# Starting the first chunk's masks during the projection phase, with an early transpose, store and reload of its destination scores

A Trainium2 kernel in raw Bass, reviewed for correctness before it was run.

## The reference

~~~python
import numpy as np
import jax
import jax.numpy as jnp
def _softmax(x, axis=-1):
    return jax.nn.softmax(x, axis=axis)
def _gelu(x):
    return jax.nn.gelu(x, approximate=True)
def _silu(x):
    return jax.nn.silu(x)
def _sigmoid(x):
    return jax.nn.sigmoid(x)
def _layernorm(x, axis=-1, eps=1e-05):
    m = jnp.mean(x, axis=axis, keepdims=True)
    v = jnp.var(x, axis=axis, keepdims=True)
    return (x - m) / jnp.sqrt(v + eps)
def _scatter_add(tgt, idx, src, axis=0):
    return tgt.at[idx].add(src)
def _segment_sum(src, seg, n):
    return jax.ops.segment_sum(src, seg, n)
kernel_name = 'mk_adj_resnorm_d1_adj_r2_269e8a'
def setup_inputs(seed: int=0):
    np.random.seed(seed)
    _w = jnp.asarray
    def _rec_inputs():
        import jax
        import jax.numpy as jnp
        _gk = jax.random.key(seed)
        x = -9.806e-05 + 1 * jax.random.normal(jax.random.fold_in(_gk, 1), (8192, 128), jnp.float32)
        _a = jax.random.bernoulli(jax.random.fold_in(_gk, 2), 0.000976562, (8192, 8192))
        _a = jnp.logical_or(_a, jnp.swapaxes(_a, -1, -2))
        _a = jnp.logical_or(_a, jnp.eye(8192, dtype=bool))
        _af = _a.astype(jnp.float32)
        adj = _af
        return (x, adj)
    x, adj = _rec_inputs()
    def _L0_gnn_setup():
        import jax, jax.numpy as jnp
        import numpy as np
        N, F_IN, HEADS, F_OUT = (2048, 128, 4, 32)
        DENSITY = 0.05
        key = jax.random.key(seed)
        k_x, k_adj, k_w, k_as, k_ad, k_b = jax.random.split(key, 6)
        x = jax.random.normal(k_x, (N, F_IN), dtype=jnp.float32)
        adj = (jax.random.uniform(k_adj, (N, N)) < DENSITY).astype(jnp.float32)
        adj = jnp.maximum(adj, jnp.eye(N, dtype=jnp.float32))
        weight = jax.random.normal(k_w, (HEADS * F_OUT, F_IN), dtype=jnp.float32) * 0.1
        att_src = jax.random.normal(k_as, (1, HEADS, F_OUT), dtype=jnp.float32) * 0.1
        att_dst = jax.random.normal(k_ad, (1, HEADS, F_OUT), dtype=jnp.float32) * 0.1
        bias = jax.random.normal(k_b, (HEADS * F_OUT,), dtype=jnp.float32) * 0.1
        return {'x': x, 'adj_matrix': adj, 'weight': weight, 'att_src': att_src, 'att_dst': att_dst, 'bias': bias}
    _L0_gnn_all = _L0_gnn_setup()
    _L0_gnn_in = {k: v for k, v in _L0_gnn_all.items() if k in ('weight', 'att_src', 'att_dst', 'bias')}
    del _L0_gnn_all
    return {'x': x, 'adj': adj, 'L0_gnn_weight': _L0_gnn_in['weight'], 'L0_gnn_att_src': _L0_gnn_in['att_src'], 'L0_gnn_att_dst': _L0_gnn_in['att_dst'], 'L0_gnn_bias': _L0_gnn_in['bias']}
def reference(x, adj, L0_gnn_weight, L0_gnn_att_src, L0_gnn_att_dst, L0_gnn_bias):
    import jax
    import jax.numpy as jnp
    def _L0_gnn_ref(x, adj_matrix, weight, att_src, att_dst, bias):
        import jax, jax.numpy as jnp
        import numpy as np
        N, F_IN, HEADS, F_OUT = (2048, 128, 4, 32)
        DENSITY = 0.05
        n = x.shape[0]
        heads = att_src.shape[1]
        f_out = weight.shape[0] // heads
        h_prime = (x @ weight.T).reshape(n, heads, f_out)
        alpha_src = jnp.sum(h_prime * att_src, axis=-1)
        alpha_dst = jnp.sum(h_prime * att_dst, axis=-1)
        C = alpha_src[None, :, :] + alpha_dst[:, None, :]
        adj_t = adj_matrix.T[..., None]
        tau = adj_t * jnp.exp(jnp.maximum(0.2 * C, C))
        tau_sum = jnp.sum(tau, axis=1, keepdims=True)
        att_weights = tau / tau_sum
        z = jnp.einsum('mnh,nhf->mhf', adj_t * att_weights, h_prime)
        return z.reshape(n, heads * f_out) + bias
    x = _layernorm(x + _L0_gnn_ref(x, adj, L0_gnn_weight, L0_gnn_att_src, L0_gnn_att_dst, L0_gnn_bias), axis=-1)
    return x
_drawn_inputs = setup_inputs
def setup_inputs(seed=0):
    import zlib
    import numpy as np
    out = dict(_drawn_inputs(seed))
    spreads = {}
    factors = {}
    for name, (base, spread) in spreads.items():
        noise = np.random.default_rng([zlib.crc32(name.encode()), seed]).standard_normal(out[name].shape)
        drawn = base * np.exp(spread * noise) if base else spread * noise
        out[name] = jnp.asarray(drawn.astype(out[name].dtype))
    for name, factor in factors.items():
        out[name] = (out[name] * factor).astype(out[name].dtype)
    return out
~~~

## The kernel before

This version passed the check below.

~~~python
from contextlib import ExitStack
import concourse.bass as bass
from concourse import mybir
P = 128
F32 = mybir.dt.float32
FP16 = mybir.dt.float16
FP8 = mybir.dt.float8e4
U16 = mybir.dt.uint16
ALU = mybir.AluOpType
ACT = mybir.ActivationFunctionType
AX_X = mybir.AxisListType.X
EPS = 1e-5
SLOPE = 0.2
LO = 2.0 ** 11
HI_SCALE = 2.0 ** 8
STEEP = 2.0 ** 64
def gat_kernel(nc, x, xT, adj, weight, weightT, att_src, att_dst, bias, out):
    N, F = x.shape
    H, FO = att_src.shape[1], att_src.shape[2]
    assert F == P and H * FO == P and H == 4
    NT = N // P
    G = 4
    NG = NT // G
    MB = 4
    MC = MB * P
    NCH = N // MC
    W = FO + 1
    VA = 4 * W
    VQ = 2 * W
    RING = 4
    UNIT = 2
    AU = 4
    UPC = NG // UNIT
    SPLIT = 2
    EXTRA = (1, 3, 6, 9, 12, 14)
    XB = 8
    NXB = NT // XB
    NQ = 8
    QT = NT // NQ
    GPQ = NG // NQ
    assert 2 * QT * H * W == MB * H * VA and GPQ == 2 and UNIT == 2
    scratch = nc.dram_tensor("dst_scores_dram", (NT, H, P), F32, kind="Internal").ap()
    with ExitStack() as ctx:
        def sb(name, shape, dt):
            return ctx.enter_context(nc.sbuf_tensor(name, shape, dt))
        def sem(name):
            return ctx.enter_context(nc.semaphore(name))
        passed = {name: sem(f"passed_{name}") for name in ("act", "dve", "pe")}
        psum = ctx.enter_context(nc.psum_tensor("psum", [P, 2 * MB, 512], F32))
        vals_am_raw = sb("vals_am", [P, NT * H * VA // 2], F32)
        vals_am = vals_am_raw[:].bitcast(FP16).rearrange("p (t h w) -> p t h w", t=NT, h=H)
        xt_sb = vals_am_raw[:, 0:N]
        feat = vals_am_raw[:, NT * H * VA // 4:NT * H * VA // 4 + NT * F].rearrange(
            "p (t h f) -> p t h f", t=NT, h=H)
        vals_a = sb("vals_a", [P, NT, H, VQ], FP16)
        masks_raw = sb("masks_raw", [P, RING * H * G * MC // 4], F32)
        masks = masks_raw[:].bitcast(FP8).rearrange("p (r h t m) -> p r h t m", r=RING, h=H, t=G)
        masks16 = masks_raw[:].bitcast(U16).rearrange("p (r h x) -> p r h x", r=RING, h=H)
        adj8 = sb("adj8", [P, AU, UNIT, G, MC], FP8)
        adj16 = adj8[:].rearrange("p a u t m -> p a u (t m)").bitcast(U16)
        drow = sb("drow", [P, 2, MB, H, P], F32)
        x_res = sb("x_res", [P, 2, MB, F], F32)
        stage_raw = sb("stage_raw", [P, MB * H * VA], F32)
        parts = stage_raw[:].rearrange("p (g s k w) -> p g s k w", g=MB * H, s=2, k=2)
        q_tmp = sb("q_tmp", [P, 2 * QT * H * W], F32)
        comb = q_tmp[:, 0:MB * H * VA // 2]
        tot = q_tmp[:, MB * H * VA // 2:MB * H * (VA // 2 + W)].rearrange(
            "p (x w) -> p x w", w=W)
        y_raw = sb("y", [P, QT * H * W], F32)
        hi_tmp = y_raw[:].rearrange("p (x w) -> p x w", w=W)
        y = y_raw[:, 0:MB * F].rearrange("p (j f) -> p j f", j=MB)
        y_out = y_raw[:, MB * F:2 * MB * F].rearrange("p (j f) -> p j f", j=MB)
        w_nat = sb("w_nat", [P, F], F32)
        w_ext = sb("w_ext", [P, F + 2 * H], F32)
        att_col = sb("att_col", [P, 2], F32)
        head_rows = sb("head_rows", [P, H], F32)
        att_diag = sb("att_diag", [P, 2, H], F32)
        bias_b = sb("bias_b", [P, F], F32)
        ident = sb("ident", [P, P], F32)
        s_col = sb("s_col", [P, NT, H], F32)
        d_col = sb("d_col", [P, NT, H], F32)
        d_tr = sb("d_tr", [P, 2, P], F32)
        s_max1 = sb("s_max1", [P, H], F32)
        s_max = sb("s_max", [P, H], F32)
        s_neg = sb("s_neg", [P, NT, H], F32)
        s_steep = sb("s_steep", [P, NT, H], F32)
        s_shift = sb("s_shift", [P, NT, H], F32)
        d_shift = sb("d_shift", [P, NT, H], F32)
        p_exp = sb("p_exp", [P, NT, H], F32)
        q_exp = sb("q_exp", [P, NT, H], F32)
        ab_arg = sb("ab_arg", [P, NT, H, 2], F32)
        ab = sb("ab", [P, NT, H, 2, 2], F32)
        den_inv = sb("den_inv", [P, MB * H, 1], F32)
        bn = sb("bn", [P, MB, 6], F32)
        mv = sb("mv", [P, MB, 2], F32)
        rstd = sb("rstd", [P, MB, 1], F32)
        half = sb("half", [P, MB, 1], F32)
        warm = sb("warm", [P, 1], F32)
        minus_lo = sb("minus_lo", [P, 1, 1], F32)
        params_loaded = sem("params_loaded")
        att_loaded = sem("att_loaded")
        att_ready = sem("att_ready")
        xt_loaded = [sem(f"xt_loaded{i}") for i in range(NXB)]
        ident_zeroed = sem("ident_zeroed")
        ident_ready = sem("ident_ready")
        bias_loaded = sem("bias_loaded")
        att_proj = sem("att_proj")
        w_ext_ready = sem("w_ext_ready")
        projected = sem("projected")
        feat_copied = sem("feat_copied")
        scores_copied = sem("scores_copied")
        d_transposed = sem("d_transposed")
        d_tr_ready = sem("d_tr_ready")
        d_stored = sem("d_stored")
        dve_step = sem("dve_step")
        max1_ready = sem("max1_ready")
        max_ready = sem("max_ready")
        exp_args = sem("exp_args")
        exps_ready = sem("exps_ready")
        exps_scaled = sem("exps_scaled")
        p_products = sem("p_products")
        q_products = sem("q_products")
        p_his = sem("p_his")
        q_his = sem("q_his")
        p_los = sem("p_los")
        q_los = sem("q_los")
        hi_scaled = sem("hi_scaled")
        vals_ready = sem("vals_ready")
        drow_loaded = [sem(f"drow_loaded{i}") for i in range(2)]
        xres_loaded = [sem(f"xres_loaded{i}") for i in range(2)]
        adj_loaded = [sem(f"adj_loaded{i}") for i in range(AU)]
        slot_free = sem("slot_free")
        act_masks = sem("act_masks")
        dve_masks = sem("dve_masks")
        masks_ready = sem("masks_ready")
        block_done = sem("block_done")
        block_free = sem("block_free")
        pool_step = sem("pool_step")
        den_ready = sem("den_ready")
        den_inverted = sem("den_inverted")
        y_ready = sem("y_ready")
        var_ready = sem("var_ready")
        rstd_ready = sem("rstd_ready")
        bn_done = sem("bn_done")
        mv_ready = sem("mv_ready")
        out_ready = sem("out_ready")
        out_stored = sem("out_stored")
        xT_b = xT.rearrange("f (b n) -> b f n", b=NXB)
        adj_u = adj.rearrange("(u t p) m -> u p t m", u=UPC, t=UNIT * G)
        x_c = x.rearrange("(c j p) f -> c p j f", c=NCH, j=MB)
        out_c = out.rearrange("(c j p) f -> c p j f", c=NCH, j=MB)
        drow_c = scratch.rearrange("(c j) h p -> c (j h p)", c=NCH)
        def half_of(tmp, q):
            return tmp[:, q % 2 * QT * H * W:(q % 2 + 1) * QT * H * W]
        def part_views(q):
            tiles = slice(q * QT, (q + 1) * QT)
            return (vals_am[:, tiles].rearrange("p t h w -> p (t h) w"),
                    vals_a[:, tiles].rearrange("p t h w -> p (t h) w"),
                    half_of(stage_raw, q).rearrange("p (x w) -> p x w", w=W),
                    half_of(q_tmp, q).rearrange("p (x w) -> p x w", w=W))
        def times_head_factor(engine, tmp, h, e, tiles, done):
            ev = e[:, tiles].rearrange("p t h -> p (t h)").unsqueeze(2)
            tv = tmp.rearrange("p (x w) -> p x w", w=W)
            engine.tensor_tensor(tv[:, :, 0:FO], h[:, tiles].rearrange("p t h f -> p (t h) f"),
                                 ev.to_broadcast([P, QT * H, FO]), ALU.mult).then_inc(done, 1)
            engine.tensor_copy(tv[:, :, FO:W], ev).then_inc(done, 1)
        block = ctx.enter_context(nc.Block())
        @block.sync
        def _(sp):
            for k, att in enumerate((att_src, att_dst)):
                sp.dma_start(att_col[:, k:k + 1], att.rearrange("a h f -> (h f) a")).then_inc(att_loaded, 16)
            sp.dma_start(w_nat[:], weight).then_inc(params_loaded, 16)
            sp.dma_start(w_ext[:, 0:F], weightT).then_inc(params_loaded, 16)
            for b in range(NXB):
                sp.dma_start(xt_sb[:, b * XB * P:(b + 1) * XB * P], xT_b[b]).then_inc(xt_loaded[b], 16)
            sp.dma_start(bias_b[:], bias.rearrange("(a f) -> a f", a=1).to_broadcast([P, F])).then_inc(
                bias_loaded, 16)
            sp.wait_ge(d_tr_ready, 1)
            sp.dma_start(scratch.rearrange("(k t) h p -> (t h) k p", k=2), d_tr[:]).then_inc(d_stored, 16)
            sp.wait_ge(d_stored, 16)
            def load_scores(c, k):
                sp.dma_start(drow[:, k].rearrange("p j h m -> p (j h m)"),
                             drow_c[bass.ds(c, 1), :].to_broadcast([P, MB * H * P])).then_inc(drow_loaded[k], 16)
            def load_x(c, k):
                sp.dma_start(x_res[:, k], x_c[bass.ds(c, 1)].rearrange("a p j f -> p (a j) f")).then_inc(
                    xres_loaded[k], 16)
            def store_chunk(c):
                sp.wait_ge(out_ready, c + 1)
                sp.dma_start(out_c[bass.ds(c, 1)].rearrange("a p j f -> p (a j) f"), y_out).then_inc(
                    out_stored, 16)
            for k in range(2):
                load_scores(k, k)
                load_x(k, k)
            with sp.Fori(0, NCH // 2 - 1) as i:
                for k in range(2):
                    sp.wait_ge(act_masks, NG * (2 * i + k + 1))
                    sp.wait_ge(dve_masks, NG * (2 * i + k + 1))
                    load_scores(2 * i + k + 2, k)
                    store_chunk(2 * i + k)
                    load_x(2 * i + k + 2, k)
            store_chunk(NCH - 2)
            store_chunk(NCH - 1)
            sp.wait_ge(out_stored, 16 * NCH)
        @block.gpsimd
        def _(pool):
            nc.gpsimd.memset(ident[:], 0.0).then_inc(ident_zeroed, 1)
            pool.wait_ge(ident_zeroed, 1)
            nc.gpsimd.affine_select(out=ident[:], in_=ident[:], compare_op=ALU.not_equal, fill=1.0, base=0,
                                    pattern=[[-1, P]], channel_multiplier=1).then_inc(ident_ready, 1)
            nc.gpsimd.memset(minus_lo[:], -LO)
            nc.gpsimd.memset(half[:], -0.5).then_inc(pool_step, 1)
            pool.wait_ge(pool_step, 1)
            def load_adj(u):
                if u >= AU:
                    pool.wait_ge(slot_free, RING + UNIT * (u - AU + 1))
                pool.dma_start(adj8[:, u % AU].rearrange("p u t m -> p (u t) m"),
                               adj_u[u % UPC][:, :, (u // UPC) * MC:(u // UPC + 1) * MC]).then_inc(
                                   adj_loaded[u % AU], 16)
            STEPS = 6
            def combine(c):
                n = 1 + STEPS * c
                pool.wait_ge(block_free, MB * (c + 2))
                sums = stage_raw[:].rearrange("p (x w) -> p x w", w=W)
                abv = ab[:, c * MB:(c + 1) * MB].rearrange("p j h s k -> p (j h s k)").unsqueeze(2)
                nc.gpsimd.tensor_tensor(sums, sums, abv.to_broadcast([P, 4 * MB * H, W]), ALU.mult).then_inc(
                    pool_step, 1)
                pool.wait_ge(pool_step, n + 1)
                hl = stage_raw[:].rearrange("p (x k w) -> p x k w", k=2, w=W)
                nc.gpsimd.tensor_tensor(comb.rearrange("p (x w) -> p x w", w=W), hl[:, :, 0], hl[:, :, 1],
                                        ALU.add).then_inc(pool_step, 1)
                pool.wait_ge(pool_step, n + 2)
            def total(c):
                c2 = comb.rearrange("p (x s w) -> p x s w", s=2, w=W)
                nc.gpsimd.tensor_tensor(tot, c2[:, :, 0], c2[:, :, 1], ALU.add).then_inc(den_ready, 1)
            def residual(c):
                n = 3 + STEPS * c
                k = c % 2
                pool.wait_ge(xres_loaded[k], 16 * (c // 2 + 1))
                xv = x_res[:, k]
                nc.gpsimd.tensor_tensor(xv, xv, bias_b[:].unsqueeze(1).to_broadcast([P, MB, F]), ALU.add).then_inc(
                    pool_step, 1)
                pool.wait_ge(den_inverted, c + 1)
                yv = y.rearrange("p j (h f) -> p (j h) f", h=H)
                nc.gpsimd.tensor_tensor(yv, tot[:, :, 0:FO], den_inv[:].to_broadcast([P, MB * H, FO]),
                                        ALU.mult).then_inc(pool_step, 1)
                pool.wait_ge(pool_step, n + 2)
                nc.gpsimd.tensor_tensor(y, y, xv, ALU.add).then_inc(y_ready, 1)
            def inverse_std(c, n):
                pool.wait_ge(mv_ready, c + 1)
                nc.gpsimd.tensor_scalar(rstd[:], mv[:, :, 1:2], EPS, None, ALU.add).then_inc(pool_step, 1)
                pool.wait_ge(pool_step, n + 1)
                nc.gpsimd.tensor_tensor(rstd[:], rstd[:], half[:], ALU.pow).then_inc(rstd_ready, 1)
            def normalise(c):
                n = 6 + STEPS * c
                inverse_std(c, n - 1)
                nc.gpsimd.tensor_tensor(y, y, mv[:, :, 0:1].to_broadcast([P, MB, F]), ALU.subtract).then_inc(
                    pool_step, 1)
                pool.wait_ge(pool_step, n + 1)
                pool.wait_ge(rstd_ready, c + 1)
                if c:
                    pool.wait_ge(out_stored, 16 * c)
                nc.gpsimd.tensor_tensor(y_out, y, rstd[:].to_broadcast([P, MB, F]), ALU.mult).then_inc(
                    out_ready, 1)
            def chunk(c):
                for u in range(UPC):
                    if c:
                        load_adj(c * UPC + u)
                    if c and u == 3:
                        combine(c - 1)
                        total(c - 1)
                    if c and u == 4:
                        residual(c - 1)
                    if c and u == 6:
                        normalise(c - 1)
            for u in range(AU):
                load_adj(u)
            pool.wait_ge(max1_ready, 1)
            nc.gpsimd.partition_all_reduce(s_max[:], s_max1[:], P, bass.bass_isa.ReduceOp.max).then_inc(max_ready, 1)
            def products(q):
                if q >= 2:
                    for read in (p_his, q_his, p_los, q_los):
                        pool.wait_ge(read, q - 1)
                tiles = slice(q * QT, (q + 1) * QT)
                if q >= 1:
                    pool.wait_ge(p_products, 2 * q)
                    times_head_factor(nc.gpsimd, half_of(stage_raw, q), feat, p_exp, tiles, p_products)
                times_head_factor(nc.gpsimd, half_of(q_tmp, q), feat, q_exp, tiles, q_products)
            def q_low(q):
                _, vq, _, qt = part_views(q)
                pool.wait_ge(q_los, q)
                pool.wait_ge(q_his, q + 1)
                nc.gpsimd.tensor_tensor(hi_tmp, vq[:, :, 0:W], minus_lo[:].to_broadcast([P, QT * H, W]),
                                        ALU.mult).then_inc(hi_scaled, 1)
                pool.wait_ge(hi_scaled, q)
                pool.wait_ge(q_products, 2 * (q + 1))
                nc.gpsimd.tensor_tensor(vq[:, :, W:2 * W], hi_tmp, qt, ALU.add).then_inc(q_los, 1)
            pool.wait_ge(exps_scaled, 1)
            for q in range(NQ + 1):
                if q < NQ:
                    products(q)
                if AU <= q < NQ:
                    load_adj(q)
                if q >= 2:
                    q_low(q - 1)
            pool.wait_ge(q_los, NQ)
            pool.wait_ge(bias_loaded, 16)
            for c in range(NCH):
                chunk(c)
            inverse_std(NCH - 1, 1 + STEPS * (NCH - 1))
        @block.scalar
        def _(act):
            def copy_features(batches):
                for b in batches:
                    act.wait_ge(projected, b + 1)
                    src = psum[:, MB * (b % 2):MB * (b % 2 + 1), 0:2 * (F + 2 * H)].rearrange(
                        "p a (t f) -> p a t f", t=2)[:, :, :, 0:F]
                    dst = feat[:, b * XB:(b + 1) * XB].rearrange("p (a t) h f -> p a t (h f)", t=2)
                    nc.scalar.activation(dst, src, ACT.Copy).then_inc(feat_copied, 1)
            def exponentials():
                act.wait_ge(exp_args, 1)
                nc.scalar.activation(p_exp[:], s_shift[:], ACT.Exp)
                nc.scalar.activation(q_exp[:], s_shift[:], ACT.Exp, scale=SLOPE)
                nc.scalar.activation(ab[:, :, :, :, 0], ab_arg[:], ACT.Exp).then_inc(exps_ready, 1)
            def high_parts(q):
                va, vq, pt, qt = part_views(q)
                act.wait_ge(p_products, 2 * (q + 1))
                act.wait_ge(q_products, 2 * (q + 1))
                nc.scalar.activation(va[:, :, 0:W], pt, ACT.Copy, scale=1.0 / LO).then_inc(p_his, 1)
                nc.scalar.activation(vq[:, :, 0:W], qt, ACT.Copy, scale=1.0 / LO).then_inc(q_his, 1)
            def compare(c, k, g):
                act.wait_ge(slot_free, NG * c + g + 1)
                act.sem_inc(passed["act"], 1)
                heads = [(h, t) for h in range(SPLIT) for t in range(G)] + [(SPLIT, 0)] * (g in EXTRA)
                for h, t in heads:
                    n = g * G + t
                    last = nc.scalar.activation(
                        masks[:, g % RING, h, t, :].rearrange("p (j m) -> p j m", j=MB), drow[:, k, :, h, :],
                        ACT.Sigmoid, scale=STEEP, bias=s_steep[:, n, h:h + 1], saturate=False)
                last.then_inc(act_masks, 1)
            def copy_out(c, first=False):
                for j in range(MB):
                    if j < MB - 1:
                        act.wait_ge(block_done, (MB - 1) * c + j + 1)
                    else:
                        act.wait_ge(slot_free, RING + NG * (c + 1))
                    if j == 0 and not first:
                        act.wait_ge(den_ready, c)
                    nc.scalar.activation(
                        stage_raw[:, j * H * VA:(j + 1) * H * VA].rearrange("p (a w) -> p a w", a=2),
                        psum[:, 2 * j:2 * j + 2, 0:2 * VA], ACT.Copy).then_inc(block_free, 1)
            def chunk(c, k, loads, tail):
                act.wait_ge(drow_loaded[k], 16 * loads)
                for g in range(NG):
                    compare(c, k, g)
                    if g == (1 if tail == "first" else 2) and tail:
                        copy_out(c - 1, first=tail == "first")
            copy_features(range(NXB))
            exponentials()
            nc.scalar.activation(warm[:], s_shift[:, 0, 0:1], ACT.Sigmoid)
            high_parts(0)
            act.wait_ge(drow_loaded[0], 16)
            for g in range(NG):
                compare(0, 0, g)
                if g % GPQ == 1 and g + 1 < NG:
                    high_parts(g // GPQ + 1)
            chunk(1, 1, 1, "first")
            with act.Fori(1, NCH // 2) as i:
                chunk(2 * i, 0, i + 1, True)
                chunk(2 * i + 1, 1, i + 1, True)
            copy_out(NCH - 1)
        @block.vector
        def _(dve):
            steps = [0]
            def link(ins):
                steps[0] += 1
                ins.then_inc(dve_step, 1)
                dve.wait_ge(dve_step, steps[0])
            link(nc.vector.memset(head_rows[:], 0.0))
            for h in range(H):
                link(nc.vector.memset(head_rows[h * FO:(h + 1) * FO, h:h + 1], 1.0))
            dve.wait_ge(att_loaded, 32)
            nc.vector.tensor_tensor(att_diag[:], att_col[:].unsqueeze(2).to_broadcast([P, 2, H]),
                                    head_rows[:].unsqueeze(1).to_broadcast([P, 2, H]), ALU.mult).then_inc(
                                        att_ready, 1)
            dve.wait_ge(params_loaded, 32)
            dve.wait_ge(att_proj, 1)
            nc.vector.tensor_copy(w_ext[:, F:F + 2 * H], psum[:, 6, 0:2 * H]).then_inc(w_ext_ready, 1)
            for b in range(NXB):
                dve.wait_ge(feat_copied, b + 1)
                src = psum[:, MB * (b % 2):MB * (b % 2 + 1), 0:2 * (F + 2 * H)].rearrange(
                    "p a (t f) -> p a t f", t=2)
                for k, col in enumerate((s_col, d_col)):
                    dst = col[:, b * XB:(b + 1) * XB].rearrange("p (a t) h -> p a t h", t=2)
                    last = nc.vector.tensor_copy(dst, src[:, :, :, F + k * H:F + (k + 1) * H])
                last.then_inc(scores_copied, 1)
            dve.wait_ge(scores_copied, NXB)
            nc.vector.tensor_reduce(s_max1[:], s_col[:].rearrange("p t h -> p h t"), AX_X, ALU.max).then_inc(
                max1_ready, 1)
            nc.vector.tensor_scalar(s_neg[:], s_col[:], -1.0, None, ALU.mult)
            link(nc.vector.tensor_scalar(s_steep[:], s_col[:], STEEP, None, ALU.mult))
            dve.wait_ge(d_transposed, 1)
            nc.vector.tensor_copy(d_tr[:], psum[:, 0, 0:2 * P].rearrange("p (k m) -> p k m", k=2)).then_inc(
                d_tr_ready, 1)
            dve.wait_ge(max_ready, 1)
            sm = s_max[:].unsqueeze(1).to_broadcast([P, NT, H])
            nc.vector.tensor_tensor(s_shift[:], s_col[:], sm, ALU.subtract)
            link(nc.vector.tensor_tensor(d_shift[:], d_col[:], sm, ALU.add))
            nc.vector.tensor_scalar(ab_arg[:, :, :, 0], d_shift[:], 1.0 - SLOPE, 0.0, ALU.mult, ALU.min)
            nc.vector.tensor_scalar(ab_arg[:, :, :, 1], d_shift[:], SLOPE - 1.0, 0.0, ALU.mult, ALU.min).then_inc(
                exp_args, 1)
            dve.wait_ge(exps_ready, 1)
            nc.vector.tensor_scalar(q_exp[:], q_exp[:], HI_SCALE * LO, None, ALU.mult).then_inc(exps_scaled, 1)
            link(nc.vector.tensor_scalar(p_exp[:], p_exp[:], HI_SCALE * LO, None, ALU.mult))
            nc.vector.tensor_scalar(ab[:, :, :, :, 1], ab[:, :, :, :, 0], 1.0 / LO, None, ALU.mult)
            def low_parts(q):
                va, vq, pt, qt = part_views(q)
                work = [(pt, va, p_products, p_his, p_los)] + [(qt, vq, q_products, q_his, q_los)] * (q == 0)
                for tmp, v, made, his, los in work:
                    dve.wait_ge(made, 2 * (q + 1))
                    dve.wait_ge(his, q + 1)
                    nc.vector.scalar_tensor_tensor(out=v[:, :, W:2 * W], in0=v[:, :, 0:W], scalar=-LO, in1=tmp,
                                                   op0=ALU.mult, op1=ALU.add).then_inc(los, 1)
            def minus_q(q):
                va, vq, _, _ = part_views(q)
                dve.wait_ge(p_los, q + 1)
                dve.wait_ge(q_los, q + 1)
                nc.vector.tensor_scalar(va[:, :, VQ:VA], vq, -1.0, None, ALU.mult).then_inc(vals_ready, 1)
            def masks_of(c, k, g):
                r = g % RING
                dve.wait_ge(slot_free, NG * c + g + 1)
                dve.sem_inc(passed["dve"], 1)
                for h in range(SPLIT, H):
                    for t in range(int(h == SPLIT and g in EXTRA), G):
                        n = g * G + t
                        last = nc.vector.tensor_scalar(
                            masks[:, r, h, t, :].rearrange("p (j m) -> p j m", j=MB), drow[:, k, :, h, :],
                            s_neg[:, n, h:h + 1], None, ALU.is_gt, saturate=False)
                last.then_inc(dve_masks, 1)
            def and_adj(c, g):
                r = g % RING
                u = g // UNIT
                dve.wait_ge(adj_loaded[u % AU], 16 * ((UPC // AU) * c + u // AU + 1))
                for lo, hi, done in ((0, SPLIT, act_masks), (SPLIT, H, dve_masks)):
                    dve.wait_ge(done, NG * c + g + 1)
                    m = masks16[:, r, lo:hi]
                    a = adj16[:, u % AU, g % UNIT].unsqueeze(1).to_broadcast([P, hi - lo, G * MC // 2])
                    nc.vector.tensor_tensor(m, m, a, ALU.bitwise_and).then_inc(masks_ready, 1)
            def invert(c):
                dve.wait_ge(den_ready, c + 1)
                nc.vector.reciprocal(den_inv[:], tot[:, :, FO:W]).then_inc(den_inverted, 1)
            def stats(c):
                dve.wait_ge(y_ready, c + 1)
                for j in range(MB):
                    last = nc.vector.bn_stats(bn[:, j], y[:, j])
                last.then_inc(bn_done, 1)
                dve.wait_ge(bn_done, c + 1)
                dve.sem_inc(passed["dve"], 1)
                for j in range(MB):
                    last = nc.vector.bn_aggr(mv[:, j], bn[:, j])
                last.then_inc(mv_ready, 1)
            def chunk(c, k, loads, tail):
                dve.wait_ge(drow_loaded[k], 16 * loads)
                for g in range(NG):
                    masks_of(c, k, g)
                    and_adj(c, g)
                    if tail and g == 7:
                        invert(c - 1)
                    if tail and g == 9:
                        stats(c - 1)
            times_head_factor(nc.vector, half_of(stage_raw, 0), feat, p_exp, slice(0, QT), p_products)
            low_parts(0)
            minus_q(0)
            dve.wait_ge(drow_loaded[0], 16)
            for g in range(NG):
                masks_of(0, 0, g)
                if g and g % GPQ == 0:
                    low_parts(g // GPQ)
                    minus_q(g // GPQ)
                and_adj(0, g)
            chunk(1, 1, 1, True)
            with dve.Fori(1, NCH // 2) as i:
                chunk(2 * i, 0, i + 1, True)
                chunk(2 * i + 1, 1, i + 1, True)
            e = NCH - 1
            last_sums = stage_raw[:].rearrange("p (j x k w) -> p j x k w", j=MB, k=2, w=W)
            cj = q_tmp[:, 0:2 * H * W].rearrange("p (x w) -> p x w", w=W)
            c2 = q_tmp[:, 0:2 * H * W].rearrange("p (x s w) -> p x s w", s=2, w=W)
            tj = tot[:, 0:H]
            dve.wait_ge(xres_loaded[e % 2], 16 * NCH // 2)
            dve.wait_ge(y_ready, e)
            dve.wait_ge(out_stored, 16 * e)
            link(nc.vector.tensor_tensor(x_res[:, e % 2], x_res[:, e % 2],
                                         bias_b[:].unsqueeze(1).to_broadcast([P, MB, F]), ALU.add))
            for j in range(MB):
                dve.wait_ge(block_free, MB * NCH + j + 1)
                abj = ab[:, MB * e + j].rearrange("p h s k -> p (h s) k")[:, :, 0:1]
                link(nc.vector.scalar_tensor_tensor(out=cj, in0=last_sums[:, j, :, 1], scalar=1.0 / LO,
                                                    in1=last_sums[:, j, :, 0], op0=ALU.mult, op1=ALU.add))
                link(nc.vector.tensor_tensor(cj, cj, abj.to_broadcast([P, 2 * H, W]), ALU.mult))
                link(nc.vector.tensor_tensor(tj, c2[:, :, 0], c2[:, :, 1], ALU.add))
                link(nc.vector.reciprocal(den_inv[:, 0:H], tj[:, :, FO:W]))
                link(nc.vector.tensor_tensor(y[:, j].rearrange("p (h f) -> p h f", h=H), tj[:, :, 0:FO],
                                             den_inv[:, 0:H].to_broadcast([P, H, FO]), ALU.mult))
                link(nc.vector.tensor_tensor(y[:, j], y[:, j], x_res[:, e % 2, j], ALU.add))
                link(nc.vector.bn_stats(bn[:, j], y[:, j]))
                last = nc.vector.bn_aggr(mv[:, j], bn[:, j])
            last.then_inc(mv_ready, 1)
            dve.wait_ge(mv_ready, NCH)
            dve.wait_ge(rstd_ready, NCH)
            for j in range(MB):
                last = nc.vector.tensor_scalar(y_out[:, j], y[:, j], mv[:, j, 0:1], rstd[:, j],
                                               ALU.subtract, ALU.mult)
            last.then_inc(out_ready, 1)
        @block.tensor
        def _(pe):
            pe.sem_inc(slot_free, RING)
            pe.wait_ge(params_loaded, 32)
            pe.wait_ge(att_ready, 1)
            nc.tensor.matmul(psum[:, 6, 0:2 * H], w_nat[:], att_diag[:].rearrange("p k h -> p (k h)"), start=True, stop=True).then_inc(
                att_proj, 1)
            pe.wait_ge(w_ext_ready, 1)
            for b in range(NXB):
                pe.wait_ge(xt_loaded[b], 16)
                if b >= 2:
                    pe.wait_ge(feat_copied, b - 1)
                    pe.wait_ge(scores_copied, b - 1)
                for i in range(XB):
                    n = b * XB + i
                    o = (i % 2) * (F + 2 * H)
                    last = nc.tensor.matmul(psum[:, MB * (b % 2) + i // 2, o:o + F + 2 * H],
                                            xt_sb[:, n * P:(n + 1) * P], w_ext[:], start=True, stop=True,
                                            skip_group_check=True)
                last.then_inc(projected, 1)
            pe.wait_ge(ident_ready, 1)
            pe.wait_ge(scores_copied, NXB)
            for k in range(2):
                last = nc.tensor.matmul(psum[:, 0, k * P:(k + 1) * P],
                                        d_col[:, k * NT // 2:(k + 1) * NT // 2].rearrange("p t h -> p (t h)"),
                                        ident[:], start=True, stop=True, skip_group_check=True)
            last.then_inc(d_transposed, 1)
            pe.wait_ge(d_tr_ready, 1)
            pe.sem_inc(block_free, MB)
            with pe.Fori(0, NCH) as c:
                for g in range(NG):
                    r = g % RING
                    pe.wait_ge(masks_ready, 2 * (NG * c + g + 1))
                    pe.sem_inc(passed["pe"], 1)
                    if g % GPQ == 0:
                        pe.wait_ge(vals_ready, g // GPQ + 1)
                    for j in range(MB):
                        if g == 0:
                            pe.wait_ge(block_free, MB * c + j + 1)
                            pe.sem_inc(passed["pe"], 1)
                        js = slice(j * P, (j + 1) * P)
                        for t in range(G):
                            n = g * G + t
                            first, final = n == 0, n == NT - 1
                            for h in range(H):
                                o = (h % 2) * VA
                                nc.tensor.matmul(psum[:, 2 * j + h // 2, o:o + VA], masks[:, r, h, t, js],
                                                 vals_am[:, n, h, :], start=first and h % 2 == 0, stop=False,
                                                 skip_group_check=True)
                            for a in range(2):
                                o = psum[:, 2 * j + a, 0:2 * VA].rearrange("p (h w) -> p h w", h=2)[:, :, VQ:VA]
                                last = nc.tensor.matmul(o, adj8[:, g // UNIT % AU, g % UNIT, t, js], vals_a[:, n, 2 * a:2 * a + 2, :],
                                                        start=False, stop=final, skip_group_check=True)
                        if g == NG - 1 and j < MB - 1:
                            last.then_inc(block_done, 1)
                    last.then_inc(slot_free, 1)
    return nc
_INS = ['x', 'xT', 'adj', 'L0_gnn_weight', 'weightT', 'L0_gnn_att_src', 'L0_gnn_att_dst', 'L0_gnn_bias']
def kernel(**inputs):
    import numpy as _np
    import concourse.bacc as _bacc
    from concourse import mybir as _mybir
    from concourse.bass_utils import run_bass_kernel_spmd as _run
    laid = {k: _np.asarray(v) for k, v in inputs.items()}
    laid['xT'] = laid['x'].T
    laid['weightT'] = laid['L0_gnn_weight'].T
    nc = _bacc.Bacc("TRN2", target_bir_lowering=False, num_devices=1)
    arrays, args = {}, []
    for name in _INS:
        a = _np.ascontiguousarray(laid[name])
        arrays[f"in_{name}_dram"] = a
        args.append(nc.dram_tensor(f"in_{name}_dram", a.shape, _mybir.dt.from_np(a.dtype), kind="ExternalInput").ap())
    out = nc.dram_tensor("out_dram", laid['x'].shape, _mybir.dt.float32, kind="ExternalOutput").ap()
    gat_kernel(nc, *args, out)
    r = _run(nc, [arrays], core_ids=[0])
    return r.results[0]["out_dram"]
~~~

## The change

The kernel's first adjacency group no longer waits for every score to be projected, transposed and written to DRAM. After the first projection batch the tensor engine transposes the destination scores of tiles 0 to 3, and a small DRAM round trip broadcasts them into `drow[:, 0]`. VectorE then builds all four heads of group 0's masks, heads 0 to 2 after its last three score copies and head 3 after `exp_args`. ScalarE drops its share of group 0, signals it with a bare increment, and brings its high-part conversions forward. Adjacency loads are held until the last `xT` batch has landed, so the projection inputs get the DMA engines first.

~~~diff
--- before.py
+++ after.py
@@ -39,8 +39,9 @@
     QT = NT // NQ
     GPQ = NG // NQ
     assert 2 * QT * H * W == MB * H * VA and GPQ == 2 and UNIT == 2
     scratch = nc.dram_tensor("dst_scores_dram", (NT, H, P), F32, kind="Internal").ap()
+    first_scores = nc.dram_tensor("first_dst_scores_dram", (MB * H, P), F32, kind="Internal").ap()
     with ExitStack() as ctx:
         def sb(name, shape, dt):
             return ctx.enter_context(nc.sbuf_tensor(name, shape, dt))
         def sem(name):
@@ -79,8 +80,9 @@
         ident = sb("ident", [P, P], F32)
         s_col = sb("s_col", [P, NT, H], F32)
         d_col = sb("d_col", [P, NT, H], F32)
         d_tr = sb("d_tr", [P, 2, P], F32)
+        d_tr_first = sb("d_tr_first", [MB * H, P], F32)
         s_max1 = sb("s_max1", [P, H], F32)
         s_max = sb("s_max", [P, H], F32)
         s_neg = sb("s_neg", [P, NT, H], F32)
         s_steep = sb("s_steep", [P, NT, H], F32)
@@ -111,12 +113,16 @@
         scores_copied = sem("scores_copied")
         d_transposed = sem("d_transposed")
         d_tr_ready = sem("d_tr_ready")
         d_stored = sem("d_stored")
+        first_transposed = sem("first_transposed")
+        first_ready = sem("first_ready")
+        first_stored = sem("first_stored")
         dve_step = sem("dve_step")
         max1_ready = sem("max1_ready")
         max_ready = sem("max_ready")
         exp_args = sem("exp_args")
+        first_thresholds = sem("first_thresholds")
         exps_ready = sem("exps_ready")
         exps_scaled = sem("exps_scaled")
         p_products = sem("p_products")
         q_products = sem("q_products")
@@ -170,10 +176,19 @@
             for k, att in enumerate((att_src, att_dst)):
                 sp.dma_start(att_col[:, k:k + 1], att.rearrange("a h f -> (h f) a")).then_inc(att_loaded, 16)
             sp.dma_start(w_nat[:], weight).then_inc(params_loaded, 16)
             sp.dma_start(w_ext[:, 0:F], weightT).then_inc(params_loaded, 16)
-            for b in range(NXB):
-                sp.dma_start(xt_sb[:, b * XB * P:(b + 1) * XB * P], xT_b[b]).then_inc(xt_loaded[b], 16)
+            def load_xt(batches):
+                for b in batches:
+                    sp.dma_start(xt_sb[:, b * XB * P:(b + 1) * XB * P], xT_b[b]).then_inc(xt_loaded[b], 16)
+            load_xt(range(NXB - 2))
+            sp.wait_ge(first_ready, 1)
+            sp.dma_start(first_scores, d_tr_first[:]).then_inc(first_stored, 16)
+            load_xt(range(NXB - 2, NXB))
+            sp.wait_ge(first_stored, 16)
+            sp.dma_start(drow[:, 0].rearrange("p j h m -> p (j h m)"),
+                         first_scores.rearrange("(a j) m -> a (j m)", a=1).to_broadcast([P, MB * H * P])).then_inc(
+                             drow_loaded[0], 16)
             sp.dma_start(bias_b[:], bias.rearrange("(a f) -> a f", a=1).to_broadcast([P, F])).then_inc(
                 bias_loaded, 16)
             sp.wait_ge(d_tr_ready, 1)
             sp.dma_start(scratch.rearrange("(k t) h p -> (t h) k p", k=2), d_tr[:]).then_inc(d_stored, 16)
@@ -187,10 +202,10 @@
             def store_chunk(c):
                 sp.wait_ge(out_ready, c + 1)
                 sp.dma_start(out_c[bass.ds(c, 1)].rearrange("a p j f -> p (a j) f"), y_out).then_inc(
                     out_stored, 16)
+            load_scores(1, 1)
             for k in range(2):
-                load_scores(k, k)
                 load_x(k, k)
             with sp.Fori(0, NCH // 2 - 1) as i:
                 for k in range(2):
                     sp.wait_ge(act_masks, NG * (2 * i + k + 1))
@@ -271,8 +286,9 @@
                     if c and u == 4:
                         residual(c - 1)
                     if c and u == 6:
                         normalise(c - 1)
+            pool.wait_ge(xt_loaded[NXB - 1], 16)
             for u in range(AU):
                 load_adj(u)
             pool.wait_ge(max1_ready, 1)
             nc.gpsimd.partition_all_reduce(s_max[:], s_max1[:], P, bass.bass_isa.ReduceOp.max).then_inc(max_ready, 1)
@@ -357,10 +373,12 @@
             copy_features(range(NXB))
             exponentials()
             nc.scalar.activation(warm[:], s_shift[:, 0, 0:1], ACT.Sigmoid)
             high_parts(0)
+            act.sem_inc(act_masks, 1)
+            high_parts(1)
             act.wait_ge(drow_loaded[0], 16)
-            for g in range(NG):
+            for g in range(1, NG):
                 compare(0, 0, g)
                 if g % GPQ == 1 and g + 1 < NG:
                     high_parts(g // GPQ + 1)
             chunk(1, 1, 1, "first")
@@ -384,20 +402,39 @@
                                         att_ready, 1)
             dve.wait_ge(params_loaded, 32)
             dve.wait_ge(att_proj, 1)
             nc.vector.tensor_copy(w_ext[:, F:F + 2 * H], psum[:, 6, 0:2 * H]).then_inc(w_ext_ready, 1)
+            def first_group_masks(h):
+                dve.wait_ge(drow_loaded[0], 16)
+                dve.wait_ge(first_thresholds, 1)
+                for t in range(G):
+                    last = nc.vector.tensor_scalar(
+                        masks[:, 0, h, t, :].rearrange("p (j m) -> p j m", j=MB), drow[:, 0, :, h, :],
+                        s_neg[:, t, h:h + 1], None, ALU.is_gt, saturate=False)
+                if h == H - 1:
+                    last.then_inc(dve_masks, 1)
+            EARLY = NXB - H + 1
             for b in range(NXB):
                 dve.wait_ge(feat_copied, b + 1)
                 src = psum[:, MB * (b % 2):MB * (b % 2 + 1), 0:2 * (F + 2 * H)].rearrange(
                     "p a (t f) -> p a t f", t=2)
                 for k, col in enumerate((s_col, d_col)):
                     dst = col[:, b * XB:(b + 1) * XB].rearrange("p (a t) h -> p a t h", t=2)
                     last = nc.vector.tensor_copy(dst, src[:, :, :, F + k * H:F + (k + 1) * H])
                 last.then_inc(scores_copied, 1)
+                if b == 0:
+                    dve.wait_ge(scores_copied, 1)
+                    nc.vector.tensor_scalar(s_neg[:, 0:G], s_col[:, 0:G], -1.0, None, ALU.mult).then_inc(
+                        first_thresholds, 1)
+                if b == 1:
+                    dve.wait_ge(first_transposed, 1)
+                    nc.vector.tensor_copy(d_tr_first[:], psum[0:MB * H, 0, 0:P]).then_inc(first_ready, 1)
+                if EARLY <= b < EARLY + H - 1:
+                    first_group_masks(b - EARLY)
             dve.wait_ge(scores_copied, NXB)
             nc.vector.tensor_reduce(s_max1[:], s_col[:].rearrange("p t h -> p h t"), AX_X, ALU.max).then_inc(
                 max1_ready, 1)
-            nc.vector.tensor_scalar(s_neg[:], s_col[:], -1.0, None, ALU.mult)
+            nc.vector.tensor_scalar(s_neg[:, G:NT], s_col[:, G:NT], -1.0, None, ALU.mult)
             link(nc.vector.tensor_scalar(s_steep[:], s_col[:], STEEP, None, ALU.mult))
             dve.wait_ge(d_transposed, 1)
             nc.vector.tensor_copy(d_tr[:], psum[:, 0, 0:2 * P].rearrange("p (k m) -> p k m", k=2)).then_inc(
                 d_tr_ready, 1)
@@ -407,8 +444,9 @@
             link(nc.vector.tensor_tensor(d_shift[:], d_col[:], sm, ALU.add))
             nc.vector.tensor_scalar(ab_arg[:, :, :, 0], d_shift[:], 1.0 - SLOPE, 0.0, ALU.mult, ALU.min)
             nc.vector.tensor_scalar(ab_arg[:, :, :, 1], d_shift[:], SLOPE - 1.0, 0.0, ALU.mult, ALU.min).then_inc(
                 exp_args, 1)
+            first_group_masks(H - 1)
             dve.wait_ge(exps_ready, 1)
             nc.vector.tensor_scalar(q_exp[:], q_exp[:], HI_SCALE * LO, None, ALU.mult).then_inc(exps_scaled, 1)
             link(nc.vector.tensor_scalar(p_exp[:], p_exp[:], HI_SCALE * LO, None, ALU.mult))
             nc.vector.tensor_scalar(ab[:, :, :, :, 1], ab[:, :, :, :, 0], 1.0 / LO, None, ALU.mult)
@@ -467,14 +505,14 @@
                         invert(c - 1)
                     if tail and g == 9:
                         stats(c - 1)
             times_head_factor(nc.vector, half_of(stage_raw, 0), feat, p_exp, slice(0, QT), p_products)
+            and_adj(0, 0)
             low_parts(0)
             minus_q(0)
-            dve.wait_ge(drow_loaded[0], 16)
-            for g in range(NG):
+            for g in range(1, NG):
                 masks_of(0, 0, g)
-                if g and g % GPQ == 0:
+                if g % GPQ == 0:
                     low_parts(g // GPQ)
                     minus_q(g // GPQ)
                 and_adj(0, g)
             chunk(1, 1, 1, True)
@@ -520,8 +558,16 @@
                 att_proj, 1)
             pe.wait_ge(w_ext_ready, 1)
             for b in range(NXB):
                 pe.wait_ge(xt_loaded[b], 16)
+                if b == 2:
+                    pe.wait_ge(ident_ready, 1)
+                    pe.wait_ge(feat_copied, 1)
+                    pe.wait_ge(scores_copied, 1)
+                    nc.tensor.matmul(psum[0:MB * H, 0, 0:P], d_col[:, 0:MB].rearrange("p t h -> p (t h)"),
+                                     ident[:], start=True, stop=True, skip_group_check=True).then_inc(
+                                         first_transposed, 1)
+                    pe.wait_ge(first_ready, 1)
                 if b >= 2:
                     pe.wait_ge(feat_copied, b - 1)
                     pe.wait_ge(scores_copied, b - 1)
                 for i in range(XB):
~~~

## The check

The check is the build for the chip, then a run in the instruction-level simulator with its race detector on. The run must end, and the outputs must be finite and agree with the reference within bounds. The ways it can end:

A. it passes
B. a data race: two accesses to the same memory (SBUF, PSUM or DRAM) that nothing orders, a PSUM bank conflict among them
C. a semaphore race: a wait that different increments can meet, or an increment or clear that is not ordered with a wait and can change what the wait sees
D. deadlock or hang: instructions wait on each other for ever, whether the build finds the cycle, the simulator stops, or the run times out
E. NaN or inf turns up in an output or on the way
F. wrong values: finite, but they differ from the reference by more than the check allows
G. a read of memory that was never written or still holds another tile's data, or an access out of bounds
H. the build refuses the kernel: no space, an operand or instruction that the hardware rules do not allow, or a check of the builder such as low-precision accumulation
I. the chip stops the program with an error

## The review, before the run

**Early transpose.** PE's `b == 2` matmul writes bank 0, partitions 0-15. It waits for `feat_copied` 1 and `scores_copied` 1, so both readers of batch 0 have finished. VectorE copies it out at `b == 1` after `first_transposed`, and PE waits for `first_ready` before batch 2 reuses banks 0-3. Batch 1 sits in banks 4-7. Safe.

**Cycle check.** `first_ready` needs `att_loaded`, `params_loaded`, `xt_loaded[0]`, `xt_loaded[1]`, `xt_loaded[2]` and `ident_ready`. SP issues batches 0-5 before waiting on it, and Pool makes `ident` before its new `xt_loaded[NXB - 1]` wait. No cycle.

**DRAM round trip.** SP waits for `first_stored` 16 before the broadcast read. Row `t*H+h` of `d_tr_first` matches the `(j h m)` order of `drow`. `drow_loaded[0]` still gets one 16 for chunk 0.

**Group 0 masks.** `EARLY` is 5, so heads 0-2 run at b = 5, 6, 7 and head 3 after `exp_args`. `first_thresholds` orders `s_neg[:, 0:G]`, and tiles 4-63 are filled later. Heads 0 and 1 are read back under only an `act_masks` wait. The earlier `scores_copied, NXB` wait already covers both writes, because it is met by a later VectorE instruction. `dve_masks` is 1 + 15 = 16 for chunk 0, and `act_masks` is also 1 + 15. Slot 0 is fresh, so no `slot_free` wait is needed.

**Space.** Roughly 210,400 bytes per partition after the extra 512, below about 212,800. There are four new semaphores.

**High parts: the least trusted place.** ScalarE now runs `high_parts(0)`, `act.sem_inc(act_masks, 1)`, `high_parts(1)`, then `for g in range(1, NG)`. The loop body still contains `if g % GPQ == 1 and g + 1 < NG: high_parts(g // GPQ + 1)`. At g = 1 the test holds and the argument is 0 + 1 = 1. Dropping g = 0 from the range does not drop that call, so `high_parts(1)` is issued twice. In the old loop the g = 1 call was the only one.

The second call waits only for `p_products` and `q_products` at 4, which are already met. It rewrites `va[:, :, 0:W]` and `vq[:, :, 0:W]` of part 1 and rereads half 1 of `stage_raw` and `q_tmp`. The consumers were released by the first call:

- Pool's `q_low(1)` waits for `q_his` ≥ 2 and reads `vq[:, :, 0:W]`. Nothing orders that read with the second ScalarE write. Pool gets there after `products(2)`, while ScalarE gets there after the nine activations of `compare(0, 0, 1)`, so the two are close in time.
- VectorE's `low_parts(1)` waits for `p_his` ≥ 2 and reads `va[:, :, 0:W]`. Its latest ScalarE ordering is `act_masks` ≥ 2 in `and_adj(0, 1)`, which precedes the second call.
- `products(3)` overwrites half 1 once `p_his`, `q_his`, `p_los` and `q_los` reach 2, with no order against the second call's reads.

The rewritten values are identical, but the accesses are still unordered.

The counts then stay one ahead. After the duplicate, `p_his` and `q_his` are 3, which is the value `low_parts(2)` and `q_low(2)` take to mean part 2 is ready. `high_parts(2)` runs only after `compare(0, 0, 3)`. Pool may therefore read part 2 of `vals_a`, a tensor nothing has written there. That comes after the part 1 conflict.

All increments of `p_his` and `q_his` come from ScalarE in program order. The signature is therefore unordered data, not an ambiguous semaphore. The extra counts release waits early, so nothing hangs.

**Numerics.** `is_gt` against `-s` gives the same predicate as the saturated sigmoid. Safe.

Chances: A 5%, B 80%, C 4%, D 1%, E 4%, F 2%, G 3%, H 1%, I 0%.

Forecast: B

## The result

The version failed with a data race.

~~~text
RaceCondition: Single-core race (core 0)
WRITE(vals_am) without proper synchronization with prior op WRITE(vals_am) which is Activation instruction #15, but this WRITE is only synchronized with Activation instructions through #11.
Prior Instruction I-854 : ACT Activation wait:S[q_products]>=4 out=[dt.float16@vals_am_set+4224:[[33792, 128], [132, 32], [1, 33]]] in=[dt.float32@stage_raw_set+1056:[[2112, 128], [1, 1056]], 0, 0.00048828125, 0] func=ActivationFunctionType.Copy  update:S[p_his]++1
Current Instruction I-870 : ACT Activation wait:S[q_products]>=4 out=[dt.float16@vals_am_set+4224:[[33792, 128], [132, 32], [1, 33]]] in=[dt.float32@stage_raw_set+1056:[[2112, 128], [1, 1056]], 0, 0.00048828125, 0] func=ActivationFunctionType.Copy  update:S[p_his]++1
~~~

## The repair

A later version passed the same check. Against the failing version:

~~~diff
--- before.py
+++ after.py
@@ -375,7 +375,6 @@
             nc.scalar.activation(warm[:], s_shift[:, 0, 0:1], ACT.Sigmoid)
             high_parts(0)
             act.sem_inc(act_masks, 1)
-            high_parts(1)
             act.wait_ge(drow_loaded[0], 16)
             for g in range(1, NG):
                 compare(0, 0, g)
~~~

## Why

**The fault.** `high_parts(1)` is issued twice on ScalarE. The change added it before the loop:

`act.sem_inc(act_masks, 1)`
`high_parts(1)`

The loop became `for g in range(1, NG):`, but its body still holds `if g % GPQ == 1 and g + 1 < NG:` followed by `high_parts(g // GPQ + 1)`. With GPQ = 2, the test holds at g = 1 and the argument is 0 + 1 = 1. The call that the early line was meant to replace belonged to g = 1, not to the dropped g = 0.

**How the message arises.** Both printed instructions have the same output and input.
- The output offset 4224 in fp16 is 8 tiles × 4 heads × 132, the start of part 1 in `vals_am`.
- The input offset 1056 is QT·H·W = 8·4·33, half 1 of `stage_raw`.
- The wait on `q_products` for 4 is `2 * (q + 1)` at q = 1.

Counting activations from 1, there are 8 in `copy_features`, 3 in `exponentials`, 1 for `warm` and 2 in `high_parts(0)`. The first activation of the early `high_parts(1)` is therefore the 15th, which matches "Activation instruction #15".

The 11th is the one that increments `exps_ready`. VectorE waits for it before `exps_scaled`, and Pool waits for that before the `q_products` increments. This chain proves ScalarE progress only through #11.

Nothing ScalarE meets between the two calls proves more. In `compare(0, 0, 1)`, `slot_free` needs 2, and `pe.sem_inc(slot_free, RING)` already gave 4. `drow_loaded[0]` descends from the early round trip. The detector does not accept ScalarE's program order as ordering two writes, so it reports write against write.

**Other damage from the same line.** The duplicate puts `p_his` and `q_his` one ahead, ending at 9 instead of 8. A count of 3 can then be reached before `high_parts(2)` runs, although `low_parts(2)` and `q_low(2)` take 3 to mean that part 2 is ready. The second call also rereads half 1 and rewrites part 1 after its consumers were released. The run stopped before showing any of this.

**The repair.** It deletes the early `high_parts(1)` and nothing else. The loop then calls parts 1 to 7 at g = 1, 3, …, 13, and g = 15 fails `g + 1 < NG`. With the call before the loop, each part is converted once, and the counts mean again what the waits assume.

This cures the fault rather than silencing the check, because the second access no longer exists. The price is that part 1 is converted after `compare(0, 0, 1)`, where it stood before the change.

The early transpose, the DRAM round trip, `first_group_masks`, the bare `act_masks` increment and Pool's `xt_loaded[NXB - 1]` wait are unchanged in the version that passed. They have nothing to do with the fault.

**Not settled.** The evidence does not show which further conflicts the detector would have reported, or whether the early release would ever have yielded NaN or wrong values. Keeping the early call and skipping the one at g = 1 would also leave one call per part; not run.

## On a chip

The reported pair alone would probably do little harm: both instructions are on ScalarE, whose queue the Trainium skill's page "PSUM — Partial Sum Buffer" calls strict FIFO, and they write the same values as long as `products(3)` has not yet refilled half 1. By the code, the real danger is the count that runs one ahead, which allows `low_parts(2)` and `q_low(2)` to read part 2 before it is converted. Whether timing would ever let that happen is not shown.

## The review in hindsight

The review was right in cause and letter. The deciding step was to evaluate the unchanged condition on the new range: "Dropping g = 0 from the range does not drop that call, so `high_parts(1)` is issued twice."

It did not name the pair that the tool reported. It listed conflicts of ScalarE with Pool and VectorE, and passed over the simplest one, the second ScalarE write against the first. Listing what ScalarE waits on between the two calls would have shown it: `slot_free` ≥ 2 is met by PE's opening increment of 4 and `drow_loaded[0]` by the early round trip, so neither confirms the first write.

One sentence is too firm. "The rewritten values are identical" stands directly after the remark that `products(3)` may overwrite half 1 with no order against the second call's reads. If that overwrite came first, the values would differ, so the claim holds only under a timing that no semaphore enforces.

## What to carry to other kernels

When a call is hoisted out of a loop and the loop's range is trimmed, evaluate the loop's remaining conditions for the first few trips and list which arguments each call receives. Count the increments of every semaphore in the hoisted code, because a repeated call lets later waits pass one step early. Two writes of the same bytes by one engine other than TensorE still need an ordering that the race detector can see: here program order on ScalarE was not enough, even though the two instructions were identical.
